# A change to a kernel

A Trainium2 kernel in raw Bass. Each change is traced through the code before it is run; then its result is given, and at the end why.

## The inputs

The reference program's inputs, by name, type and shape:

~~~text
x: float32 [128, 64, 1024]
itok_B_0_7: int32 [128]
itok_B_2182_4065: int32 [128]
itok_B_78_3631: int32 [128]
_lenS: int32 [128]
L0_cond_W_sess: float32 [8, 64, 128]
L0_cond_b_sess: float32 [8, 128]
L0_cond_W2: float32 [128, 64]
L0_cond_b2: float32 [64]
L1_cond_log_dt: float32 [64]
L1_cond_C: float32 [64, 64, 2]
L1_cond_log_A_real: float32 [64, 64]
L1_cond_A_imag: float32 [64, 64]
L1_cond_D: float32 [64]
~~~

## The kernel

This version passes the check below. Parts that the changes do not touch are left out, as marked.

~~~python
import math
from contextlib import ExitStack
import concourse.bass as bass
from concourse import mybir
ALU = mybir.AluOpType
ACT = mybir.ActivationFunctionType
AX_X = mybir.AxisListType.X
F32 = mybir.dt.float32
F16 = mybir.dt.float16
I32 = mybir.dt.int32
P = 128
SCALE = 256.0
UNSCALE = 1.0 / (SCALE * SCALE)
MAGIC = 12582912.0
TWO_PI_PARTS = (6.28125, 0.0019353071795864769)
LN2_PARTS = (0.693359375, -2.12194440054691e-04)
PI_BELOW = 3.1415925
def build_cond_residual(
    nc: bass.Bass,
    x: bass.AP,
    session_ids: bass.AP,
    seq_lens: bass.AP,
# ... lines 23 to 34 left out
):
    B, H, T = x.shape
    S, _, HID = W_sess.shape
    N = A_imag.shape[1]
    assert B == P and HID == P and 2 * H == P and 2 * N == P
    HALF = T // 2
    PAIRS = B // 2
    NB = T // P
    TA = TB = 32
    LOW, HIGH = 4, 8
    TIMES = 2 * (LOW + HIGH)
    assert TA * TB == T and HALF == 512 and LOW * HIGH == TA == TB
    KROW = T + P
    x1_dram = nc.dram_tensor("x1_scratch", (H, B, T), F32).ap()
    k_scratch = nc.dram_tensor("k_halves", (2, H, KROW), F16)
    k_dram = k_scratch.ap()
    NX = 8
    NS = 4
    NT = 4
    AHEAD = 2
    with ExitStack() as ctx:
        def sb(name, shape, dt):
            return ctx.enter_context(nc.sbuf_tensor(name, shape, dt))
        def sem(name):
            return ctx.enter_context(nc.semaphore(name))
        psum = ctx.enter_context(nc.psum_tensor("psum", [P, 8, HALF], F32))
        ident = sb("ident", [P, P], F32)
        iota_t = sb("iota_t", [P, T], F32)
        chan_of_part = sb("chan_of_part", [P, 1], F32)
        part_index = sb("part_index", [P, 1], F32)
# ... lines 65 to 87 left out
        zeros16 = sb("zeros16", [H, P], F16)
# ... lines 89 to 100 left out
        low = sb("low", [P, 4, H, LOW], F32)
        gmat = sb("gmat", [P, H, TA], F32)
        emat = sb("emat", [P, H, TB], F32)
        outer = sb("outer", [P, H, TA], F32)
        is_top = sb("is_top", [P, 1], F32)
        is_bottom = sb("is_bottom", [P, 1], F32)
        k_hi = sb("k_hi", [TA, H, TB], F16)
        k_lo = sb("k_lo", [TA, H, TB], F16)
        d_all = sb("d_all", [TA, H], F32)
        is_last = sb("is_last", [TA, 1], F32)
        d_last = sb("d_last", [TA, H], F32)
        xt = sb("xt", [P, NX, T], F32)
        xs = sb("xs", [P, NS, 2, T], F16)
        hid = sb("hid", [P, 2, 2, T], F32)
        tmp = sb("tmp", [P, T], F32)
        toep = sb("toep", [P, NT, 2, T], F16)
        u_hi = sb("u_hi", [P, 2, NB, P], F16)
        u_lo = sb("u_lo", [P, 2, NB, P], F16)
        ys = sb("ys", [P, 2, T], F32)
        s_ids = sem("s_ids")
        s_par = sem("s_par")
        s_wraw = sem("s_wraw")
        s_small = sem("s_small")
        s_iota = sem("s_iota")
        s_ident0 = sem("s_ident0")
# ... lines 126 to 139 left out
        s_inv = sem("s_inv")
        s_pool = sem("s_pool")
        s_parC = sem("s_parC")
        s_trig = sem("s_trig")
        s_gmat = sem("s_gmat")
        s_kmm = sem("s_kmm")
        s_ksplit = sem("s_ksplit")
        s_kstored = sem("s_kstored")
        x_loaded = [sem(f"x_loaded{n}") for n in range(NX)]
        x1_stored = [sem(f"x1_stored{n}") for n in range(NX)]
        scale_copied = sem("scale_copied")
        hi_by_act = [sem(f"hi_by_act{j}") for j in range(2)]
        hi_by_pool = sem("hi_by_pool")
# ... lines 153 to 161 left out
        u_hi_done = sem("u_hi_done")
        u_split = sem("u_split")
        conv_done = sem("conv_done")
        y_scaled = sem("y_scaled")
        out_ready = sem("out_ready")
        mask_ready = sem("mask_ready")
        act_passed = sem("act_passed")
        pool_passed = sem("pool_passed")
        dve_passed = sem("dve_passed")
        tmp_done = sem("tmp_done")
        def hid_banks(j):
            return psum[:, 2 * j:2 * j + 2, :]
        def mlp_banks(s):
            return psum[:, 4 + 2 * (s % 2):6 + 2 * (s % 2), :]
        def flat(banks):
            return banks.rearrange("p a n -> p (a n)")
        def turn_bank(q):
            return psum[:, q, :]
        def y_banks(h):
            return psum[:, 2 + 2 * (h % 2):4 + 2 * (h % 2), :].rearrange("p a n -> p (a n)")
        mask = psum[:, 6:8, :].rearrange("p a n -> p (a n)")
        small_col = {}
        def sm(name):
            if name not in small_col:
                small_col[name] = len(small_col)
            return small[:, small_col[name], :]
        kpsum = psum[0:TA, 4:8, :].rearrange("p a n -> p (a n)").rearrange("p (h b) -> p h b", b=TB)
        STEPS = PAIRS // NX
        K_STEP = 5
        RECIPROCAL_STEP = 1
        POOL_TURN = 3
        POOL_PAIR = POOL_TURN * NX
        CSTEPS = H // NX
        block = ctx.enter_context(nc.Block())
        @block.sync
        def _(sp):
            for ap, src in ((sid_i, session_ids), (cnt_i, channel_counts), (seq_i, seq_lens)):
                sp.dma_start(ap[:], src.partition_broadcast(P)).then_inc(s_ids, 16)
            sp.dma_start(len_i[:], conv_lens.rearrange("(b a) -> b a", a=1)).then_inc(s_ids, 16)
            for j in range(2):
                sp.dma_start(ws_raw[j * H:(j + 1) * H, :, :], W_sess.rearrange("s c d -> c s d")).then_inc(s_wraw, 16)
            def load_x(p, slot):
                sp.dma_start(xt[:, slot, :], x[bass.ds(2 * p, 2)].rearrange("b c t -> (b c) t")).then_inc(x_loaded[slot], 16)
            def store_x1(p, slot):
                for j in range(2):
                    sp.dma_start(x1_dram[:, bass.ds(2 * p + j, 1), :].rearrange("c b t -> (c b) t"),
                                 xt[j * H:(j + 1) * H, slot, :]).then_inc(x1_stored[slot], 16)
            def stage1_step(i, first, last):
                for s in range(NX):
                    p = i * NX + s
                    sp.wait_ge(x1_ready, p + 1)
                    store_x1(p, s)
                    if not (last and s > 0):
                        nxt = (s + NX - 1) % NX
                        if not (first and s == 0):
                            sp.wait_ge(x1_stored[nxt], 32 * (i + (1 if s > 0 else 0)))
                            load_x(p + NX - 1, nxt)
                    if last and 0 < s <= NT:
                        load_toeplitz(s - 1, s - 1)
            def store_kernel():
                sp.wait_ge(s_zeros, 1)
                sp.wait_ge(s_ksplit, 2)
                for half, src in enumerate((k_hi, k_lo)):
                    sp.dma_start(k_dram[half, :, 0:T].rearrange("h (a b) -> a h b", b=TB), src[:]).then_inc(s_kstored, 16)
                    sp.dma_start(k_dram[half, :, T:KROW], zeros16[:]).then_inc(s_kstored, 16)
            def load_toeplitz(h, slot):
                row = k_dram[:, bass.ds(h, 1), :]
                sp.dma_start(toep[:, slot % NT, :, :], bass.AP(k_scratch, row.offset, [[1, P], [H * KROW, 2], [1, T]])
                             ).then_inc(t_loaded[slot % NT], 16)
            for s in range(NX):
                load_x(s, s)
            stage1_step(0, True, False)
            with sp.Fori(1, K_STEP + 1) as i:
                stage1_step(i, False, False)
            store_kernel()
            with sp.Fori(K_STEP + 1, STEPS - 1) as i:
                stage1_step(i, False, False)
            sp.wait_ge(s_kstored, 64)
            stage1_step(STEPS - 1, False, True)
            def load_channel(h, slot):
                sp.dma_start(xt[:, slot, :], x1_dram[bass.ds(h, 1)].rearrange("a b t -> (a b) t")).then_inc(c_loaded[slot], 16)
            def store_out(h, slot):
                sp.dma_start(out[:, bass.ds(h, 1), :].rearrange("b a t -> (b a) t"), xt[:, slot, :]).then_inc(out_stored[slot], 16)
            def stage2_step(i, first, last):
                for s in range(NX):
                    h = i * NX + s
                    sp.wait_ge(out_ready, h + 1)
                    store_out(h, s)
                    if not (last and s > 0) and not (first and s == 0):
                        nxt = (s + NX - 1) % NX
                        sp.wait_ge(out_stored[nxt], 16 * (i + (1 if s > 0 else 0)))
                        load_channel(h + NX - 1, nxt)
                    if not (last and s + NT >= NX):
                        load_toeplitz(h + NT, s)
# ... lines 256 to 282 left out
            def link(ins):
                done[0] += 1
                ins.then_inc(s_pool, 1)
                pool.wait_ge(s_pool, done[0])
# ... lines 287 to 318 left out
            def over_times(v):
                return (v.unsqueeze(2).to_broadcast([P, H, TIMES]), times[:].unsqueeze(1).to_broadcast([P, H, TIMES]))
# ... lines 321 to 336 left out
            def over_high(dst, high):
                shape = [P, H, HIGH, LOW]
                spread_low = lambda t: t.unsqueeze(2).to_broadcast(shape)
                spread_high = lambda t: t[:, :, high].unsqueeze(3).to_broadcast(shape)
                split = lambda t: t.rearrange("p h (x y) -> p h x y", y=LOW)
                mul(split(dst), spread_low(u), spread_high(tab_c))
                link(mul(split(outer[:]), spread_low(v), spread_high(tab_im)))
                return add(dst, dst, outer[:])
# ... lines 345 to 391 left out
            def copy_scales(i):
                nc.gpsimd.tensor_copy(scale_now[:], channel_scale[:, bass.ds(i * NX, NX)]).then_inc(scale_copied, 1)
            def split_hi(i, s):
                p = i * NX + s
                pool.wait_ge(x_loaded[s], 16 * (i + 1))
                pool.wait_ge(h_ready, 2 * (p - NS) + 2)
                if s == 0:
                    pool.wait_ge(scale_copied, i - POOL_TURN + 1)
                pool.sem_inc(pool_passed, 1)
                nc.gpsimd.tensor_scalar(xs[H:P, s % NS, 1, :], xt[H:P, s, :], scale_now[H:P, s:s + 1], 1.0,
                                        ALU.mult, ALU.mult).then_inc(hi_by_pool, 1)
            def step(i, first):
                if not first:
                    pool.wait_ge(hi_by_pool, NX * i - POOL_PAIR)
                copy_scales(i)
                for s in range(NX):
                    split_hi(i, s)
# ... lines 409 to 412 left out
        def _(act):
            act.dma_start(bs_sb[:], b_sess).then_inc(s_small, 16)
            for ap, src in ((par[:, 0:N], log_A_real), (par[:, N:2 * N], A_imag),
                            (par[:, 2 * N:4 * N], C.rearrange("h n z -> h (n z)")), (ex[:, 0, :], log_dt.partition_broadcast(P))):
                act.dma_start(ap, src).then_inc(s_par, 16)
            act.dma_start(w2_sb[:], W2).then_inc(s_small, 16)
            for j in range(2):
                act.dma_start(b2_col[j * H:(j + 1) * H, :], b2.rearrange("(s a) -> s a", a=1)).then_inc(s_small, 16)
            act.dma_start(d_all[:], D.partition_broadcast(TA)).then_inc(s_small, 16)
            def split_hi(i, s, j, first):
                p = i * NX + s
                q = slice(j * H, (j + 1) * H)
                act.wait_ge(x_loaded[s], 16 * (i + 1))
                if not (first and s < NS):
                    act.wait_ge(h_ready, 2 * (p - NS) + 2)
                act.sem_inc(act_passed, 1)
                nc.scalar.activation(xs[q, s % NS, j, :], xt[q, s, :], ACT.Copy,
                                     scale=channel_scale[q, bass.ds(p, 1)]).then_inc(hi_by_act[j], 1)
            def step(i, first, last):
                for s in range(NX):
                    p = i * NX + s
                    for j in range(2):
                        act.wait_ge(h_ready, 2 * p + j + 1)
                        if j == 0 and not (first and s < 2):
                            act.wait_ge(o_ready, p - 1)
                        act.sem_inc(act_passed, 1)
                        nc.scalar.activation(hid[:, s % 2, j, :], flat(hid_banks(j)), ACT.Gelu,
                                             bias=bias_all[:, bass.ds(2 * p + j, 1)],
                                             scale=UNSCALE).then_inc(gelu_done, 1)
                        over, slot = divmod(s + AHEAD + 1, NX)
                        static = isinstance(i, int)
                        if not (last and over) and (j == 0 or static and p + AHEAD + 1 < POOL_PAIR):
                            split_hi(i + over, slot, j, first and not over)
# ... lines 446 to 448 left out
            for s in range(AHEAD + 1):
                for j in range(2):
                    split_hi(0, s, j, True)
            act.wait_ge(s_bias, 1)
            step(0, True, False)
            act.wait_ge(s_re, 1)
            nc.scalar.activation(sm("t_step"), sm("re"), ACT.Tanh, scale=0.5).then_inc(s_trig, 1)
            act.wait_ge(s_tables, 1)
            nc.scalar.activation(tab_re[:], tab_re[:], ACT.Exp).then_inc(s_trig, 1)
            one = LOW - 2
            nc.scalar.activation(sm("sin_half"), tab_im[:, :, one], ACT.Sin, scale=0.5).then_inc(s_trig, 1)
            nc.scalar.activation(sm("sin"), tab_im[:, :, one], ACT.Sin).then_inc(s_trig, 1)
            nc.scalar.activation(tab_c[:], tab_im[:], ACT.Sin, scale=0.5).then_inc(s_trig, 1)
            act.wait_ge(s_trig, 5)
            nc.scalar.activation(tab_im[:], tab_im[:], ACT.Sin).then_inc(s_trig, 1)
            for i in range(1, POOL_TURN):
                step(i, False, False)
            with act.Fori(POOL_TURN, STEPS - 1) as i:
                step(i, False, False)
            step(STEPS - 1, False, True)
            def split_hi(i, s, first):
                h = i * NX + s
                for q in range(2):
                    act.wait_ge(turned, 2 * h + q + 1)
                    if q == 0 and not (first and s < 2):
                        act.wait_ge(conv_done, h - 1)
                    nc.scalar.activation(u_hi[:, s % 2, q * (NB // 2):(q + 1) * (NB // 2), :].rearrange("p k b -> p (k b)"),
                                         turn_bank(q), ACT.Copy, scale=SCALE).then_inc(u_hi_done, 1)
            def unscale(h, s, first):
                act.wait_ge(conv_done, h + 1)
                if not (first and s < 2):
                    act.wait_ge(out_ready, h - 1)
                y = y_banks(s)
                nc.scalar.activation(ys[:, s % 2, :], bass.AP(y.tensor, y.offset + T - 1, [y.ap[0], [-1, T]]), ACT.Copy, scale=UNSCALE).then_inc(y_scaled, 1)
            def step2(i, first, last):
                for s in range(NX):
                    if s < NX - 1:
                        split_hi(i, s + 1, first)
                    elif not last:
                        split_hi(i + 1, 0, False)
                    unscale(i * NX + s, s, first)
            split_hi(0, 0, True)
            step2(0, True, False)
            with act.Fori(1, CSTEPS - 1) as i:
                step2(i, False, False)
            step2(CSTEPS - 1, False, True)
        @block.vector
        def _(dve):
            chain = [0]
            def link(ins):
                chain[0] += 1
                ins.then_inc(s_chain, 1)
                dve.wait_ge(s_chain, chain[0])
            V = nc.vector
            V.memset(zeros16[:], 0.0).then_inc(s_zeros, 1)
            dve.wait_ge(s_par, 64)
            c_parts = par[:, 2 * N:4 * N].rearrange("h (n z) -> h n z", z=2)
            for k, v in enumerate((par[:, 0:N], par[:, N:2 * N], c_parts[:, :, 0], c_parts[:, :, 1])):
                ins = V.tensor_copy(par2[:, k], v.unsqueeze(1).to_broadcast([H, 2, N]))
            ins.then_inc(s_par2, 1)
            dve.wait_ge(s_iota, 6)
            V.tensor_scalar(is_bottom[:], part_index[:], float(N), None, ALU.is_ge)
            V.tensor_scalar(is_top[:], part_index[:], float(N), None, ALU.is_lt)
            V.tensor_scalar(is_last[:], part_index[0:TA, :], float(TA - 1), None, ALU.is_equal)
            dve.wait_ge(s_parT, 1)
            V.tensor_copy(parT[:], psum[:, 6, 0:4 * H].rearrange("p (k h) -> p k h", k=4)).then_inc(s_parC, 1)
            dve.wait_ge(s_ids, 64)
            V.tensor_copy(chan_of_part[0:H, :], part_index[0:H, :])
            V.tensor_scalar(chan_of_part[H:P, :], part_index[H:P, :], float(-H), None, ALU.add)
            V.tensor_copy(sid_f[:], sid_i[:])
# ... lines 519 to 525 left out
            link(V.tensor_copy(seq_min_i[:], seq_min[:, 0:1]))
            V.tensor_scalar(onehot[:], sid_f[0:S, :], part_index[0:S, 0:1], None, ALU.is_equal).then_inc(s_onehot, 1)
            V.tensor_scalar(w_offset_f[:], sid_f[0:1, :], float(S - 1), 0.0, ALU.min, ALU.max)
            link(V.tensor_scalar(live[:], cnt_f[:], chan_of_part[:, 0:1], SCALE, ALU.is_gt, ALU.mult))
            V.tensor_scalar(w_offset[:], w_offset_f[:], 2.0 * HID, None, ALU.mult).then_inc(s_offset, 1)
            for j in range(2):
                q = slice(j * H, (j + 1) * H)
                ins = V.tensor_copy(channel_scale[q, :], live[q, :].rearrange("p (n j) -> p n j", j=2)[:, :, j])
            ins.then_inc(s_scale, 1)
            dve.wait_ge(s_wraw, 32)
            link(V.tensor_scalar(w_tab[:, :, 0, :], ws_raw[:], SCALE, None, ALU.mult))
            V.scalar_tensor_tensor(out=w_tab[:, :, 1, :], in0=ws_raw[:], scalar=SCALE, in1=w_tab[:, :, 0, :],
                                   op0=ALU.mult, op1=ALU.subtract).then_inc(s_wsplit, 1)
            dve.wait_ge(s_biasmm, 1)
            V.tensor_copy(bias_all[:], psum[:, 7, 0:B]).then_inc(s_bias, 1)
            def reciprocals():
                dve.wait_ge(s_abs2, 1)
                dve.wait_ge(s_trig, 1)
                link(V.tensor_scalar(sm("one_minus_t"), sm("t_step"), -1.0, 1.0, ALU.mult, ALU.add))
                V.reciprocal(sm("inv"), sm("abs2"))
                V.reciprocal(sm("inv_t"), sm("one_minus_t")).then_inc(s_inv, 1)
            def split_kernel():
                dve.wait_ge(s_small, 80)
                link(V.tensor_scalar(d_last[:], d_all[:], 1.0, is_last[:, 0:1], ALU.add, ALU.mult))
                dve.wait_ge(s_kmm, 1)
                link(V.tensor_tensor(kpsum[:, :, TB - 1], kpsum[:, :, TB - 1], d_last[:], ALU.add))
                V.tensor_scalar(k_hi[:], kpsum, SCALE, None, ALU.mult).then_inc(s_ksplit, 1)
                dve.wait_ge(s_ksplit, 1)
                V.scalar_tensor_tensor(out=k_lo[:].rearrange("p h b -> p (h b)"), in0=kpsum.rearrange("p h b -> p (h b)"),
                                       scalar=SCALE, in1=k_hi[:].rearrange("p h b -> p (h b)"),
                                       op0=ALU.mult, op1=ALU.subtract).then_inc(s_ksplit, 1)
            def split_lo(i, s, by_pool):
                p = i * NX + s
                for j in range(2):
                    q = slice(j * H, (j + 1) * H)
                    other = slice((1 - j) * H, (2 - j) * H)
                    if j == 1 and by_pool:
                        dve.wait_ge(hi_by_pool, p - POOL_PAIR + 1)
                    else:
                        dve.wait_ge(hi_by_act[j], p + 1)
                    V.scalar_tensor_tensor(out=xs[other, s % NS, j, :], in0=xt[q, s, :],
                                           scalar=channel_scale[q, bass.ds(p, 1)],
                                           in1=xs[q, s % NS, j, :], op0=ALU.mult, op1=ALU.subtract).then_inc(x_split, 1)
            def add_mlp(i, s, masked):
                p = i * NX + s
                dve.wait_ge(o_ready, p + 1)
                if not masked:
                    V.scalar_tensor_tensor(out=xt[:, s, :], in0=flat(mlp_banks(s)), scalar=b2_col[:, 0:1],
# ... lines 574 to 580 left out
                V.scalar_tensor_tensor(out=tmp[:], in0=iota_t[:], scalar=seq_pair[:, bass.ds(p, 1)],
                                       in1=tmp[:], op0=ALU.is_lt, op1=ALU.mult).then_inc(tmp_done, 1)
                dve.wait_ge(tmp_done, 2 * p + 2)
                V.tensor_tensor(xt[:, s, :], xt[:, s, :], tmp[:], ALU.add).then_inc(x1_ready, 1)
            def step(i, last, masked):
                for s in range(NX):
                    over, slot = divmod(s + AHEAD, NX)
                    if not (last and over):
                        split_lo(i + over, slot, not isinstance(i, int) or i + over >= POOL_TURN)
                    add_mlp(i, s, masked)
            def stage1(masked):
                for s in range(AHEAD):
                    split_lo(0, s, False)
                for i in range(RECIPROCAL_STEP):
                    step(i, False, masked)
                reciprocals()
                for i in range(RECIPROCAL_STEP, K_STEP):
                    step(i, False, masked)
                split_kernel()
                with dve.Fori(K_STEP, STEPS - 1) as i:
                    step(i, False, masked)
                step(STEPS - 1, True, masked)
            shortest = dve.value_load(seq_min_i[0:1, 0:1])
            before = chain[0]
            with dve.If(shortest < T):
                stage1(True)
            chain[0] = before
            with dve.Else():
                stage1(False)
            dve.wait_ge(x1_ready, PAIRS)
            V.tensor_scalar(mask, iota_t[:], len_f[:, 0:1], None, ALU.is_lt).then_inc(mask_ready, 1)
            dve.wait_ge(mask_ready, 1)
            def split_u(i, s):
                h = i * NX + s
                for q in range(2):
                    blocks = slice(q * (NB // 2), (q + 1) * (NB // 2))
                    dve.wait_ge(u_hi_done, 2 * h + q + 1)
                    V.scalar_tensor_tensor(out=u_lo[:, s % 2, blocks, :].rearrange("p k b -> p (k b)"),
                                           in0=turn_bank(q), scalar=SCALE,
                                           in1=u_hi[:, s % 2, blocks, :].rearrange("p k b -> p (k b)"),
                                           op0=ALU.mult, op1=ALU.subtract).then_inc(u_split, 1)
            def finish(h, s):
                dve.wait_ge(y_scaled, h + 1)
                dve.sem_inc(dve_passed, 1)
                V.copy_predicated(xt[:, s, :], mask.bitcast(I32), ys[:, s % 2, :]).then_inc(out_ready, 1)
            def step2(i, last):
                for s in range(NX):
                    if s < NX - 1:
                        split_u(i, s + 1)
                    elif not last:
                        split_u(i + 1, 0)
                    finish(i * NX + s, s)
            split_u(0, 0)
            with dve.Fori(0, CSTEPS - 1) as i:
                step2(i, False)
            step2(CSTEPS - 1, True)
        @block.tensor
        def _(pe):
            M = nc.tensor.matmul
            pe.wait_ge(s_par2, 1)
            pe.wait_ge(s_ident, 1)
            for k in range(4):
                ins = nc.tensor.transpose(psum[:, 6, k * H:(k + 1) * H], par2[:, k].rearrange("h a n -> h (a n)"),
                                          ident[0:H, 0:H])
            ins.then_inc(s_parT, 1)
            pe.wait_ge(s_small, 80)
            pe.wait_ge(s_onehot, 1)
            M(psum[:, 7, 0:B], bs_sb[:], onehot[:], start=True, stop=True).then_inc(s_biasmm, 1)
            w_flat = w_tab[:].rearrange("p s h d -> p (s h d)")
            def offsets(i):
                _, values = nc.values_load_multi_w_load_instructions(
                    w_offset[0:1, bass.ds(i * 2 * NX, 2 * NX)], engines=[mybir.EngineType.PE],
                    min_val=0, max_val=(S - 1) * 2 * HID,
                    skip_runtime_bounds_check_because="w_offset is clamped to the table where it is made")
                return values
            def hidden(i, s, j, first, at):
                p = i * NX + s
                pe.wait_ge(x_split, 2 * p + j + 1)
                if not (first and s == 0):
                    pe.wait_ge(gelu_done, 2 * (p - 1) + j + 1)
                for bank in range(2):
                    cols = slice(bank * HALF, (bank + 1) * HALF)
                    for half in range(2):
                        ins = M(hid_banks(j)[:, bank, :], w_flat[:, bass.ds(at[2 * s + j] + half * HID, HID)],
                                xs[:, s % NS, j, cols], start=(half == 0), stop=(half == 1))
                ins.then_inc(h_ready, 1)
            def output(p, s, first):
                pe.wait_ge(gelu_done, 2 * p + 2)
                if not first:
                    pe.wait_ge(x1_ready, p - 1)
                for bank in range(2):
                    for j in range(2):
                        ins = M(mlp_banks(s)[j * H:(j + 1) * H, bank, :], w2_sb[:],
                                hid[:, s % 2, j, bank * HALF:(bank + 1) * HALF], start=True, stop=True)
                ins.then_inc(o_ready, 1)
            def step(i, first, behind_kernel):
                at = offsets(i)
                for s in range(NX):
                    for j in range(2):
                        hidden(i, s, j, first, at)
                    if s == 1 and behind_kernel:
                        pe.wait_ge(s_ksplit, 2)
                    if not (s == 0 and (first or behind_kernel)):
                        output(i * NX + s - 1, (s - 1) % NX, first and s < 3)
            pe.wait_ge(s_offset, 1)
            pe.wait_ge(s_wsplit, 1)
            step(0, True, False)
            with pe.Fori(1, K_STEP) as i:
                step(i, False, False)
            output(K_STEP * NX - 1, NX - 1, False)
            pe.wait_ge(s_gmat, 1)
            pe.wait_ge(x1_ready, K_STEP * NX)
            for h in range(H):
                ins = M(kpsum[:, h, :], gmat[:, h, :], emat[:, h, :], start=True, stop=True)
            ins.then_inc(s_kmm, 1)
            step(K_STEP, False, True)
            with pe.Fori(K_STEP + 1, STEPS) as i:
                step(i, False, False)
            output(PAIRS - 1, NX - 1, False)
            def turn(i, s, first):
                h = i * NX + s
                pe.wait_ge(c_loaded[s], 16 * (i + 1))
                for q in range(2):
                    if not (first and s == 0):
                        pe.wait_ge(u_split, 2 * (h - 1) + q + 1)
                    for b in range(NB // 2):
                        k = q * (NB // 2) + b
                        ins = nc.tensor.transpose(turn_bank(q)[:, b * P:(b + 1) * P], xt[:, s, k * P:(k + 1) * P], ident[:])
                    ins.then_inc(turned, 1)
            def conv(i, s, first):
                h = i * NX + s
                pe.wait_ge(t_loaded[s % NT], 16 * (i * (NX // NT) + s // NT + 1))
                pe.wait_ge(u_split, 2 * h + 2)
                if not (first and s < 2):
                    pe.wait_ge(y_scaled, h - 1)
                y = y_banks(s)
                for k in range(NB):
                    for u, half in ((u_hi, 0), (u_hi, 1), (u_lo, 0)):
                        for bank in range(2):
                            begin, end = bank * HALF, min(T - k * P, (bank + 1) * HALF)
                            if begin >= end:
                                continue
                            ins = M(y[:, begin:end], u[:, s % 2, k, :], toep[:, s % NT, half, k * P + begin:k * P + end],
                                    start=(k == 0 and u is u_hi and half == 0),
                                    stop=(k == NB - 1 - bank * NB // 2 and u is u_lo))
                ins.then_inc(conv_done, 1)
            def step2(i, first, last):
                for s in range(NX):
                    if s < NX - 1:
                        turn(i, s + 1, first)
                    elif not last:
                        turn(i + 1, 0, False)
                    conv(i, s, first)
            pe.wait_ge(x1_ready, PAIRS)
            pe.wait_ge(mask_ready, 1)
            turn(0, 0, True)
            step2(0, True, False)
            with pe.Fori(1, CSTEPS - 1) as i:
                step2(i, False, False)
            step2(CSTEPS - 1, False, True)
_INS = ['x', 'itok_B_0_7', 'itok_B_2182_4065', 'itok_B_78_3631', '_lenS', 'L0_cond_W_sess', 'L0_cond_b_sess',
        'L0_cond_W2', 'L0_cond_b2', 'L1_cond_log_dt', 'L1_cond_C', 'L1_cond_log_A_real', 'L1_cond_A_imag', 'L1_cond_D']
_OUTS = [((128, 64, 1024), 'float32')]
def kernel(**inputs):
# ... lines 745 to 750 left out
    for name in _INS:
        a = _np.ascontiguousarray(inputs[name])
        arrays[f"in_{name}_dram"] = a
        args.append(nc.dram_tensor(f"in_{name}_dram", a.shape, _mybir.dt.from_np(a.dtype), kind="ExternalInput").ap())
    for i, (shape, dtype) in enumerate(_OUTS):
        dt = _mybir.dt.from_np(_np.dtype(dtype))
        args.append(nc.dram_tensor(f"out_{i}_dram", shape, dt, kind="ExternalOutput").ap())
# ... lines 758 to 762 left out
~~~

## The check

Each version is built for the chip and then run in the instruction-level simulator with its race detector on. The run must end, and the outputs must be finite and agree with the reference within bounds. A version can fail by a data race, a semaphore race, a deadlock, NaN or inf, wrong values, a read of memory that it has not written, or a refusal by the build. The simulator fills memory that was never written with NaN and refuses most reads of bytes that still belong to an earlier tile.

## Change 1, to the kernel above

~~~diff
--- before.py
+++ after.py
@@ -44,10 +44,14 @@
     LOW, HIGH = 4, 8
     TIMES = 2 * (LOW + HIGH)
     assert TA * TB == T and HALF == 512 and LOW * HIGH == TA == TB
-    KROW = T + P
+    Q = T // 4
+    K_COLS = T - Q
+    TW = 2 * K_COLS
+    KROW = TW + P
     x1_dram = nc.dram_tensor("x1_scratch", (H, B, T), F32).ap()
+    k_dram = nc.dram_tensor("k_bounce", (H, T), F32).ap()
     k_scratch = nc.dram_tensor("k_halves", (2, H, KROW), F16)
-    k_dram = k_scratch.ap()
+    halves_dram = k_scratch.ap()
     NX = 8
     NS = 4
     NT = 4
@@ -104,19 +108,23 @@
         outer = sb("outer", [P, H, TA], F32)
         is_top = sb("is_top", [P, 1], F32)
         is_bottom = sb("is_bottom", [P, 1], F32)
-        k_hi = sb("k_hi", [TA, H, TB], F16)
-        k_lo = sb("k_lo", [TA, H, TB], F16)
-        d_all = sb("d_all", [TA, H], F32)
-        is_last = sb("is_last", [TA, 1], F32)
-        d_last = sb("d_last", [TA, H], F32)
+        k_raw = sb("k_raw", [TA, H, TB], F32)
+        k_early = sb("k_early", [H, K_COLS], F32)
+        k_rows = sb("k_rows", [H, 2, K_COLS], F32)
+        k_hi = sb("k_hi", [H, 2, K_COLS], F16)
+        k_lo = sb("k_lo", [H, 2, K_COLS], F16)
+        d_col = sb("d_col", [H, 1], F32)
         xt = sb("xt", [P, NX, T], F32)
         xs = sb("xs", [P, NS, 2, T], F16)
         hid = sb("hid", [P, 2, 2, T], F32)
         tmp = sb("tmp", [P, T], F32)
-        toep = sb("toep", [P, NT, 2, T], F16)
-        u_hi = sb("u_hi", [P, 2, NB, P], F16)
-        u_lo = sb("u_lo", [P, 2, NB, P], F16)
-        ys = sb("ys", [P, 2, T], F32)
+        toep = sb("toep", [P, NT, 2, TW], F16)
+        u_hi = xs[:, 0, :, :].rearrange("p s (k b) -> p s k b", b=P)
+        u_lo = xs[:, 1, :, :].rearrange("p s (k b) -> p s k b", b=P)
+        v_hi = xs[:, 2, :, 0:Q]
+        v_lo = xs[:, 3, :, 0:Q]
+        v32 = hid[:, 1, :, 0:Q]
+        ys = hid[:, 0, :, :]
         s_ids = sem("s_ids")
         s_par = sem("s_par")
         s_wraw = sem("s_wraw")
@@ -143,6 +151,9 @@
         s_trig = sem("s_trig")
         s_gmat = sem("s_gmat")
         s_kmm = sem("s_kmm")
+        s_kraw = sem("s_kraw")
+        s_kbounce = sem("s_kbounce")
+        s_krow = sem("s_krow")
         s_ksplit = sem("s_ksplit")
         s_kstored = sem("s_kstored")
         x_loaded = [sem(f"x_loaded{n}") for n in range(NX)]
@@ -165,6 +176,10 @@
         y_scaled = sem("y_scaled")
         out_ready = sem("out_ready")
         mask_ready = sem("mask_ready")
+        v_made = sem("v_made")
+        v_hi_done = sem("v_hi_done")
+        v_split = sem("v_split")
+        combined = sem("combined")
         act_passed = sem("act_passed")
         pool_passed = sem("pool_passed")
         dve_passed = sem("dve_passed")
@@ -179,7 +194,9 @@
             return psum[:, q, :]
         def y_banks(h):
             return psum[:, 2 + 2 * (h % 2):4 + 2 * (h % 2), :].rearrange("p a n -> p (a n)")
-        mask = psum[:, 6:8, :].rearrange("p a n -> p (a n)")
+        def v_bank(h):
+            return psum[:, 6 + h % 2, 0:Q]
+        mask = iota_t[:]
         small_col = {}
         def sm(name):
             if name not in small_col:
@@ -187,9 +204,10 @@
             return small[:, small_col[name], :]
         kpsum = psum[0:TA, 4:8, :].rearrange("p a n -> p (a n)").rearrange("p (h b) -> p h b", b=TB)
         STEPS = PAIRS // NX
-        K_STEP = 5
+        K_STEP = 4
         RECIPROCAL_STEP = 1
         POOL_TURN = 3
+        SPLIT_STEP = 5
         POOL_PAIR = POOL_TURN * NX
         CSTEPS = H // NX
         block = ctx.enter_context(nc.Block())
@@ -206,8 +224,10 @@
                 for j in range(2):
                     sp.dma_start(x1_dram[:, bass.ds(2 * p + j, 1), :].rearrange("c b t -> (c b) t"),
                                  xt[j * H:(j + 1) * H, slot, :]).then_inc(x1_stored[slot], 16)
-            def stage1_step(i, first, last):
+            def stage1_step(i, first, last, midway=None):
                 for s in range(NX):
+                    if midway and s == NX // 2:
+                        midway()
                     p = i * NX + s
                     sp.wait_ge(x1_ready, p + 1)
                     store_x1(p, s)
@@ -218,23 +238,32 @@
                             load_x(p + NX - 1, nxt)
                     if last and 0 < s <= NT:
                         load_toeplitz(s - 1, s - 1)
+            def turn_kernel():
+                sp.wait_ge(s_kraw, 1)
+                sp.dma_start(k_dram.rearrange("h (a b) -> a h b", b=TB), k_raw[:]).then_inc(s_kbounce, 16)
+                sp.wait_ge(s_kbounce, 16)
+                sp.dma_start(k_early[:], k_dram[:, 0:K_COLS]).then_inc(s_krow, 16)
+                sp.dma_start(k_rows[:, 1, :], k_dram[:, Q:T]).then_inc(s_krow, 16)
             def store_kernel():
                 sp.wait_ge(s_zeros, 1)
                 sp.wait_ge(s_ksplit, 2)
                 for half, src in enumerate((k_hi, k_lo)):
-                    sp.dma_start(k_dram[half, :, 0:T].rearrange("h (a b) -> a h b", b=TB), src[:]).then_inc(s_kstored, 16)
-                    sp.dma_start(k_dram[half, :, T:KROW], zeros16[:]).then_inc(s_kstored, 16)
+                    sp.dma_start(halves_dram[half, :, 0:TW], src[:].rearrange("h a n -> h (a n)")).then_inc(s_kstored, 16)
+                    sp.dma_start(halves_dram[half, :, TW:KROW], zeros16[:]).then_inc(s_kstored, 16)
             def load_toeplitz(h, slot):
-                row = k_dram[:, bass.ds(h, 1), :]
-                sp.dma_start(toep[:, slot % NT, :, :], bass.AP(k_scratch, row.offset, [[1, P], [H * KROW, 2], [1, T]])
+                row = halves_dram[:, bass.ds(h, 1), :]
+                sp.dma_start(toep[:, slot % NT, :, :], bass.AP(k_scratch, row.offset, [[1, P], [H * KROW, 2], [1, TW]])
                              ).then_inc(t_loaded[slot % NT], 16)
             for s in range(NX):
                 load_x(s, s)
             stage1_step(0, True, False)
-            with sp.Fori(1, K_STEP + 1) as i:
+            with sp.Fori(1, K_STEP) as i:
+                stage1_step(i, False, False)
+            stage1_step(K_STEP, False, False, midway=turn_kernel)
+            for i in range(K_STEP + 1, SPLIT_STEP + 1):
                 stage1_step(i, False, False)
             store_kernel()
-            with sp.Fori(K_STEP + 1, STEPS - 1) as i:
+            for i in range(SPLIT_STEP + 1, STEPS - 1):
                 stage1_step(i, False, False)
             sp.wait_ge(s_kstored, 64)
             stage1_step(STEPS - 1, False, True)
@@ -418,7 +447,7 @@
             act.dma_start(w2_sb[:], W2).then_inc(s_small, 16)
             for j in range(2):
                 act.dma_start(b2_col[j * H:(j + 1) * H, :], b2.rearrange("(s a) -> s a", a=1)).then_inc(s_small, 16)
-            act.dma_start(d_all[:], D.partition_broadcast(TA)).then_inc(s_small, 16)
+            act.dma_start(d_col[:], D.rearrange("(s a) -> s a", a=1)).then_inc(s_small, 16)
             def split_hi(i, s, j, first):
                 p = i * NX + s
                 q = slice(j * H, (j + 1) * H)
@@ -463,7 +492,11 @@
             nc.scalar.activation(tab_im[:], tab_im[:], ACT.Sin).then_inc(s_trig, 1)
             for i in range(1, POOL_TURN):
                 step(i, False, False)
-            with act.Fori(POOL_TURN, STEPS - 1) as i:
+            for i in range(POOL_TURN, K_STEP):
+                step(i, False, False)
+            act.wait_ge(s_kmm, 1)
+            nc.scalar.activation(k_raw[:], kpsum, ACT.Copy).then_inc(s_kraw, 1)
+            with act.Fori(K_STEP, STEPS - 1) as i:
                 step(i, False, False)
             step(STEPS - 1, False, True)
             def split_hi(i, s, first):
@@ -474,20 +507,23 @@
                         act.wait_ge(conv_done, h - 1)
                     nc.scalar.activation(u_hi[:, s % 2, q * (NB // 2):(q + 1) * (NB // 2), :].rearrange("p k b -> p (k b)"),
                                          turn_bank(q), ACT.Copy, scale=SCALE).then_inc(u_hi_done, 1)
+                act.wait_ge(v_made, h + 1)
+                nc.scalar.activation(v_hi[:, s % 2, :], v32[:, s % 2, :], ACT.Copy, scale=SCALE).then_inc(v_hi_done, 1)
             def unscale(h, s, first):
-                act.wait_ge(conv_done, h + 1)
+                act.wait_ge(combined, h + 1)
                 if not (first and s < 2):
                     act.wait_ge(out_ready, h - 1)
                 y = y_banks(s)
-                nc.scalar.activation(ys[:, s % 2, :], bass.AP(y.tensor, y.offset + T - 1, [y.ap[0], [-1, T]]), ACT.Copy, scale=UNSCALE).then_inc(y_scaled, 1)
+                nc.scalar.activation(ys[:, s % 2, :], bass.AP(y.tensor, y.offset + T - 1, [y.ap[0], [-1, T]]), ACT.Copy,
+                                     scale=UNSCALE).then_inc(y_scaled, 1)
             def step2(i, first, last):
                 for s in range(NX):
-                    if s < NX - 1:
-                        split_hi(i, s + 1, first)
-                    elif not last:
-                        split_hi(i + 1, 0, False)
+                    over, slot = divmod(s + 2, NX)
+                    if not (last and over):
+                        split_hi(i + over, slot, first and not over)
                     unscale(i * NX + s, s, first)
             split_hi(0, 0, True)
+            split_hi(0, 1, True)
             step2(0, True, False)
             with act.Fori(1, CSTEPS - 1) as i:
                 step2(i, False, False)
@@ -509,7 +545,6 @@
             dve.wait_ge(s_iota, 6)
             V.tensor_scalar(is_bottom[:], part_index[:], float(N), None, ALU.is_ge)
             V.tensor_scalar(is_top[:], part_index[:], float(N), None, ALU.is_lt)
-            V.tensor_scalar(is_last[:], part_index[0:TA, :], float(TA - 1), None, ALU.is_equal)
             dve.wait_ge(s_parT, 1)
             V.tensor_copy(parT[:], psum[:, 6, 0:4 * H].rearrange("p (k h) -> p k h", k=4)).then_inc(s_parC, 1)
             dve.wait_ge(s_ids, 64)
@@ -546,13 +581,15 @@
                 V.reciprocal(sm("inv_t"), sm("one_minus_t")).then_inc(s_inv, 1)
             def split_kernel():
                 dve.wait_ge(s_small, 80)
-                link(V.tensor_scalar(d_last[:], d_all[:], 1.0, is_last[:, 0:1], ALU.add, ALU.mult))
-                dve.wait_ge(s_kmm, 1)
-                link(V.tensor_tensor(kpsum[:, :, TB - 1], kpsum[:, :, TB - 1], d_last[:], ALU.add))
-                V.tensor_scalar(k_hi[:], kpsum, SCALE, None, ALU.mult).then_inc(s_ksplit, 1)
+                dve.wait_ge(s_krow, 32)
+                last = k_rows[:, 1, K_COLS - 1:K_COLS]
+                link(V.tensor_tensor(k_rows[:, 0, :], k_rows[:, 1, :], k_early[:], ALU.add))
+                link(V.scalar_tensor_tensor(out=last, in0=d_col[:], scalar=1.0, in1=last, op0=ALU.add, op1=ALU.add))
+                rows = k_rows[:].rearrange("h a n -> h (a n)")
+                V.tensor_scalar(k_hi[:].rearrange("h a n -> h (a n)"), rows, SCALE, None, ALU.mult).then_inc(s_ksplit, 1)
                 dve.wait_ge(s_ksplit, 1)
-                V.scalar_tensor_tensor(out=k_lo[:].rearrange("p h b -> p (h b)"), in0=kpsum.rearrange("p h b -> p (h b)"),
-                                       scalar=SCALE, in1=k_hi[:].rearrange("p h b -> p (h b)"),
+                V.scalar_tensor_tensor(out=k_lo[:].rearrange("h a n -> h (a n)"), in0=rows, scalar=SCALE,
+                                       in1=k_hi[:].rearrange("h a n -> h (a n)"),
                                        op0=ALU.mult, op1=ALU.subtract).then_inc(s_ksplit, 1)
             def split_lo(i, s, by_pool):
                 p = i * NX + s
@@ -594,10 +631,10 @@
                 for i in range(RECIPROCAL_STEP):
                     step(i, False, masked)
                 reciprocals()
-                for i in range(RECIPROCAL_STEP, K_STEP):
+                for i in range(RECIPROCAL_STEP, SPLIT_STEP):
                     step(i, False, masked)
                 split_kernel()
-                with dve.Fori(K_STEP, STEPS - 1) as i:
+                with dve.Fori(SPLIT_STEP, STEPS - 1) as i:
                     step(i, False, masked)
                 step(STEPS - 1, True, masked)
             shortest = dve.value_load(seq_min_i[0:1, 0:1])
@@ -619,18 +656,30 @@
                                            in0=turn_bank(q), scalar=SCALE,
                                            in1=u_hi[:, s % 2, blocks, :].rearrange("p k b -> p (k b)"),
                                            op0=ALU.mult, op1=ALU.subtract).then_inc(u_split, 1)
+                    if q == 0:
+                        V.tensor_tensor(v32[:, s % 2, :], turn_bank(0)[:, 0:Q], turn_bank(0)[:, Q:2 * Q],
+                                        ALU.subtract).then_inc(v_made, 1)
+                dve.wait_ge(v_hi_done, h + 1)
+                V.scalar_tensor_tensor(out=v_lo[:, s % 2, :], in0=v32[:, s % 2, :], scalar=SCALE, in1=v_hi[:, s % 2, :],
+                                       op0=ALU.mult, op1=ALU.subtract).then_inc(v_split, 1)
+            def combine(h, s):
+                y = y_banks(s)
+                dve.wait_ge(conv_done, h + 1)
+                V.tensor_tensor(y[:, Q:2 * Q], y[:, Q:2 * Q], v_bank(s), ALU.add)
+                V.tensor_tensor(y[:, 0:Q], y[:, 0:Q], v_bank(s), ALU.subtract).then_inc(combined, 1)
             def finish(h, s):
                 dve.wait_ge(y_scaled, h + 1)
                 dve.sem_inc(dve_passed, 1)
                 V.copy_predicated(xt[:, s, :], mask.bitcast(I32), ys[:, s % 2, :]).then_inc(out_ready, 1)
             def step2(i, last):
                 for s in range(NX):
-                    if s < NX - 1:
-                        split_u(i, s + 1)
-                    elif not last:
-                        split_u(i + 1, 0)
+                    combine(i * NX + s, s)
+                    over, slot = divmod(s + 2, NX)
+                    if not (last and over):
+                        split_u(i + over, slot)
                     finish(i * NX + s, s)
             split_u(0, 0)
+            split_u(0, 1)
             with dve.Fori(0, CSTEPS - 1) as i:
                 step2(i, False)
             step2(CSTEPS - 1, True)
@@ -679,7 +728,7 @@
                     for j in range(2):
                         hidden(i, s, j, first, at)
                     if s == 1 and behind_kernel:
-                        pe.wait_ge(s_ksplit, 2)
+                        pe.wait_ge(s_kraw, 1)
                     if not (s == 0 and (first or behind_kernel)):
                         output(i * NX + s - 1, (s - 1) % NX, first and s < 3)
             pe.wait_ge(s_offset, 1)
@@ -702,7 +751,10 @@
                 pe.wait_ge(c_loaded[s], 16 * (i + 1))
                 for q in range(2):
                     if not (first and s == 0):
-                        pe.wait_ge(u_split, 2 * (h - 1) + q + 1)
+                        if q == 0:
+                            pe.wait_ge(v_made, h)
+                        else:
+                            pe.wait_ge(u_split, 2 * h)
                     for b in range(NB // 2):
                         k = q * (NB // 2) + b
                         ins = nc.tensor.transpose(turn_bank(q)[:, b * P:(b + 1) * P], xt[:, s, k * P:(k + 1) * P], ident[:])
@@ -714,15 +766,28 @@
                 if not (first and s < 2):
                     pe.wait_ge(y_scaled, h - 1)
                 y = y_banks(s)
-                for k in range(NB):
-                    for u, half in ((u_hi, 0), (u_hi, 1), (u_lo, 0)):
-                        for bank in range(2):
-                            begin, end = bank * HALF, min(T - k * P, (bank + 1) * HALF)
-                            if begin >= end:
-                                continue
-                            ins = M(y[:, begin:end], u[:, s % 2, k, :], toep[:, s % NT, half, k * P + begin:k * P + end],
-                                    start=(k == 0 and u is u_hi and half == 0),
-                                    stop=(k == NB - 1 - bank * NB // 2 and u is u_lo))
+                half_blocks = NB // 2
+                own = lambda half, begin, end: toep[:, s % NT, half, K_COLS + begin - Q:K_COLS + end - Q]
+                summed = lambda half, begin, end: toep[:, s % NT, half, begin - Q:end - Q]
+                def products(out_cols, stationary, table, begin, start, stop):
+                    width = out_cols.shape[-1]
+                    for n, (u, half) in enumerate(((0, 0), (0, 1), (1, 0))):
+                        ins = M(out_cols, stationary[u], table(half, begin, begin + width),
+                                start=start and n == 0, stop=stop and n == 2)
+                    return ins
+                for k in (half_blocks, 0, 1, 2, 3, 5, 6, 7):
+                    u = (u_hi[:, s % 2, k, :], u_lo[:, s % 2, k, :])
+                    r = k % half_blocks
+                    at = 0 if k >= half_blocks else HALF
+                    products(y[:, at:at + HALF - r * P], u, own, HALF + r * P, r == 0, r == half_blocks - 1)
+                    if k < half_blocks // 2:
+                        products(y[:, 0:Q], u, summed, Q + k * P, False, False)
+                    elif k < half_blocks:
+                        products(y[:, Q:2 * Q], u, summed, Q + k * P, False, False)
+                pe.wait_ge(v_split, h + 1)
+                for m in range(Q // P):
+                    v = tuple(t[:, s % 2, m * P:(m + 1) * P] for t in (v_hi, v_lo))
+                    ins = products(v_bank(s), v, own, Q + m * P, m == 0, m == Q // P - 1)
                 ins.then_inc(conv_done, 1)
             def step2(i, first, last):
                 for s in range(NX):
@@ -732,7 +797,6 @@
                         turn(i + 1, 0, False)
                     conv(i, s, first)
             pe.wait_ge(x1_ready, PAIRS)
-            pe.wait_ge(mask_ready, 1)
             turn(0, 0, True)
             step2(0, True, False)
             with pe.Fori(1, CSTEPS - 1) as i:
~~~

### Trace

1. Hunks in order.
- Constants: Q=256, K_COLS=768, TW=1536, KROW=1664. New DRAM `k_bounce`; the halves become `halves_dram`.
- SBUF: new `k_raw`, `k_early`, `k_rows`, `d_col`; `k_hi`/`k_lo` reshaped; `toep` widened. `u_*` and `v_*` lie in `xs`; `v32` and `ys` lie in `hid`.
- Semaphores: `s_kraw`, `s_kbounce`, `s_krow`, `v_made`, `v_hi_done`, `v_split`, `combined`.
- PSUM: `v_bank` in banks 6/7. The mask moves onto `iota_t`.
- K_STEP 5→4, SPLIT_STEP=5.
- SP: `turn_kernel` midway through step 4, new store and Toeplitz widths.
- ACT: `d_col` load, `k_raw` copy, `v_hi`, unscale behind `combined`, splits two channels ahead.
- DVE: `split_kernel` on rows, `v32`, `v_lo`, `combine`.
- PE: waits on `s_kraw`, `v_made`, `v_split`; new product list; `mask_ready` wait dropped.

2. Kernel hand-off. PE runs steps 0 to 3, then output(31), then waits `x1_ready` ≥ 32 and writes `kpsum` in banks 4-7. ACT has finished step(3) when it waits `s_kmm` ≥ 1. Could DVE fail to reach 32? Its look-ahead needs pairs 32 and 33. ACT step 3 already issued halves for slots up to 2 of step 4, and Pool supplies the other half. That closes the cycle question. PE meanwhile writes hid banks 0-3 only, and `pe.wait_ge(s_kraw, 1)` stands before output(32), the first reuse of banks 4-7.

3. SP at step 4, s=4 waits `s_kraw` ≥ 1, stores `k_raw`, waits `s_kbounce` ≥ 16, then loads two row blocks, giving `s_krow` 32. DVE runs through step 4, then waits for exactly 32. `store_kernel` comes after SP step 5 and waits `s_ksplit` ≥ 2, which DVE raises before its own step 5. Steps 6 and 7 follow, with `s_kstored` ≥ 64 from four DMAs. `s_small` still totals 80: one bias, W2, two b2, one D. No wait is left short.

4. Rows. Let kr be the row of T values. Row 0 is kr[j]+kr[j+256], row 1 is kr[j+256], j<768. Adding D+1 to `last` after the sum leaves sum[767] without it. Is that entry read? The largest summed index is k=3: 384+255+127 = 766. It is never read. The widest Toeplitz read is 127+1535 = 1662 < 1664, inside the row; past 1536 lie zeros.

5. Algebra. For k=4, `own` begins at 768+512-256 = 1024 and fills y[0:512]; k=0 fills y[512:1024] from the same 1024. k=1 shrinks to 384 columns, k=3 to 128. The summed table adds sum[kP+p+c] to y[0:256] for k=0,1 and to y[256:512] for k=2,3. The correction is kr[256+i+c] applied to u0-u1: subtracted from y[0:Q], added to y[Q:2Q]. On paper this equals the original convolution, provided `v32` really holds the difference and `combine` really adds.

6. Accumulation bits. k=4 with start writes all of bank 2 (or 4), and k=0 with start writes all of the next bank. Every later product lands on set bits. `v_bank` starts at m=0, and m=1 covers the same 256 columns. Nothing is opened twice in one bank.

7. Stage 2 order. ACT: split 0, split 1, then split 2, unscale 0. DVE: split 0, split 1, combine 0, split 2, finish 0. PE: turn 0, turn 1, conv 0, turn 2, conv 1. conv(0) needs `v_split` ≥ 1, given by DVE split 0. combine(0) needs conv_done 1. Split 2 needs turned 5, and turn 2 needs `v_made` 2 and `u_split` 4, both from split 1. ACT waits `v_made` 3 only after both u_hi halves, and DVE raises it after half 0. In a middle trip h=14, ACT's split 16 needs conv_done 15; PE then does turn 16 before conv 15. The last trip skips s=6,7. No loop of waits appears.

8. Reuse. `v_hi` slot h%2 is rewritten after conv_done ≥ h-1, which is past conv(h-2). `v32` for h is rewritten after `v_hi_done` of h-1. `v_bank` and y banks at conv(h) follow y_scaled ≥ h-1, itself behind combined(h-2). PE's turn of h into bank 0 waits `v_made` ≥ h, which follows ACT's and DVE's reads of that bank. `xs` and `hid` are idle after x1_ready = PAIRS. Is the dropped `mask_ready` wait needed? The mask no longer touches PSUM and DVE waits for it itself, so no.

9. Operand legality of the new DVE instructions. `V.tensor_tensor(v32[:, s % 2, :], turn_bank(0)[:, 0:Q], turn_bank(0)[:, Q:2 * Q], ALU.subtract)` has both tensor inputs in PSUM bank 0. The Trainium skill (PSUM) states that a VectorE instruction may take at most one tensor input from PSUM, and that with two the second is read as zeros with no error. Then `v32` = u0 - 0 instead of u0 - u1.

10. Do the two instructions of `combine` repair this? Each takes `y[...]` and `v_bank(s)`, both PSUM again. The second, `v_bank`, is read as zeros, so y[0:Q] keeps (H0+H1)u0 and y[Q:2Q] keeps (H1+H2)u1. The H1·(u0-u1) term is lost in 512 of 1024 output columns. The values are finite and far off. Older instructions printed here, such as the `turn_bank(q)` split with `u_hi` in SBUF, take one PSUM input each.

11. Remaining: `k_raw` is 2048 fp32 per partition, read from PSUM by ACT, within its stated free size. `copy_predicated` now reads the mask from SBUF. SBUF grows by roughly 6.5 KiB, and the total cannot be formed because allocations are left out. add_mlp and kernel are partly left out and are not guessed at.

12. Weighing: synchronisation, indices and accumulation hold up. The finding is the double PSUM read in `v32` and `combine`, met on every schedule. By the stated behaviour it gives finite wrong values. A refusal of the operands by the build is the next likeliest end, and a pass would require a simulator that reads both inputs. The forecast is wrong values.

Verdict before the run: it gives wrong values (chance of passing: 38 in 100).

### Result

The version was refused by the build.

~~~text
AssertionError: tensor_tensor: in0 and in1 cannot both be in PSUM; an instruction reads at most one non-scalar input from PSUM (copy one to SBUF first)
  line 822, in kernel: build_cond_residual(nc, *args)
  line 531, in build_cond_residual: @block.vector
  line 681, in _: split_u(0, 0)
  line 660, in split_u: V.tensor_tensor(v32[:, s % 2, :], turn_bank(0)[:, 0:Q], turn_bank(0)[:, Q:2 * Q],
~~~

## Trying a fix

Steps 9 and 10 hold the fault. The message's line 660, reached from 681, is step 9's subtraction of two `turn_bank(0)` slices: `in0` and `in1` both in PSUM. Step 10's two `combine` additions would be refused likewise. One operand must reach SBUF first.

~~~diff
--- before.py
+++ after.py
@@ -177,4 +177,6 @@
         out_ready = sem("out_ready")
         mask_ready = sem("mask_ready")
+        v_copied = sem("v_copied")
+        v_taken = sem("v_taken")
         v_made = sem("v_made")
         v_hi_done = sem("v_hi_done")
@@ -658,5 +660,7 @@
                                            op0=ALU.mult, op1=ALU.subtract).then_inc(u_split, 1)
                     if q == 0:
-                        V.tensor_tensor(v32[:, s % 2, :], turn_bank(0)[:, 0:Q], turn_bank(0)[:, Q:2 * Q],
+                        V.tensor_copy(v32[:, s % 2, :], turn_bank(0)[:, Q:2 * Q]).then_inc(v_copied, 1)
+                        dve.wait_ge(v_copied, h + 1)
+                        V.tensor_tensor(v32[:, s % 2, :], turn_bank(0)[:, 0:Q], v32[:, s % 2, :],
                                         ALU.subtract).then_inc(v_made, 1)
                 dve.wait_ge(v_hi_done, h + 1)
@@ -666,6 +670,8 @@
                 y = y_banks(s)
                 dve.wait_ge(conv_done, h + 1)
-                V.tensor_tensor(y[:, Q:2 * Q], y[:, Q:2 * Q], v_bank(s), ALU.add)
-                V.tensor_tensor(y[:, 0:Q], y[:, 0:Q], v_bank(s), ALU.subtract).then_inc(combined, 1)
+                V.tensor_copy(tmp[:, 0:Q], v_bank(s)).then_inc(v_taken, 1)
+                dve.wait_ge(v_taken, h + 1)
+                V.tensor_tensor(y[:, Q:2 * Q], y[:, Q:2 * Q], tmp[:, 0:Q], ALU.add)
+                V.tensor_tensor(y[:, 0:Q], y[:, 0:Q], tmp[:, 0:Q], ALU.subtract).then_inc(combined, 1)
             def finish(h, s):
                 dve.wait_ge(y_scaled, h + 1)
~~~

Each of the three instructions now reads one PSUM and one SBUF operand. Both copies are awaited at `h + 1`. `tmp` is idle after stage 1, and `finish` waits behind `combined` before the next copy overwrites it. No SBUF is added, only two semaphores. The Hankel algebra and reuse orders recount correctly. The refusal stopped the build before the PE block and any run, so a hidden race or operand fault remains the main risk; a pass is likelier. Chance of passing: 80 in 100.

The patched version passed the check.

The run confirms that staging one operand in SBUF clears the refusal, with values and races in order; it was not run on a chip. The patch cures the fault. It gives up only two extra DVE copies for each channel, each awaited at once, and a single `tmp` buffer for every channel. "two `combine` additions" is wrong: one is `ALU.add`, the other `ALU.subtract`. No other printed line needs mending.

## Why change 1 failed

The builder lets a VectorE instruction read at most one non-scalar input from PSUM, the limit that the message itself states, and it tests this as the instruction is emitted. Before the change every printed two-input instruction kept to it: for instance, `split_u` paired `turn_bank(q)` with `u_hi`, `split_kernel` paired `kpsum` with `d_last` or `k_hi`, and `finish` paired the PSUM `mask` with `ys`; ScalarE alone read the convolution's result.

On a chip. The build refuses this version, so no program exists and nothing reaches a chip.

The trace in hindsight. Steps 9 and 10 found the right operands in `v32` and in `combine`. Step 12 went wrong: it took the zero reading described for hardware as the outcome, "By the stated behaviour it gives finite wrong values", and ranked refusal second. It assumed without checking that the builder lets such an instruction through. The check's own text lists "a refusal by the build" and says that each version is built before it is run. Both operands are statically visible slices of the `psum` tensor, so a builder can test the rule at once, and a refusal there comes before any value exists.

The counts in steps 3, 4 and 11 hold on recount: `s_krow` 32, 1662 against 1664, 766 against 767, and SBUF growth of 6656 bytes per partition. The patched version has neither double read, and its pass fits what the trace found of synchronisation, indices and accumulation.

To carry over. When a change adds a VectorE instruction with two tensor inputs, trace each input to its memory. If both lie in PSUM, expect the builder to refuse it before ranking what the values would be; a scalar operand does not count.
